# A change to a kernel

A Trainium2 kernel in raw Bass. Each change is traced through the code before it is run; then its result is given, and at the end why.

## The inputs

From the reference program:

~~~python
kernel_name = 'mk_seq_postln_d1_jaxref_r8_7d66d2'
~~~

The reference program's inputs, by name, type and shape:

~~~text
L0_attn_x: float32 [4, 1024, 256]
L0_attn_in_proj_w: float32 [1160, 256]
L0_attn_conv_w: float32 [640, 4]
L0_attn_conv_b: float32 [640]
L0_attn_dt_bias: float32 [8]
L0_attn_A_log: float32 [8]
L0_attn_D: float32 [8]
L0_attn_ssm_norm_w: float32 [512]
L0_attn_out_proj_w: float32 [256, 512]
L0_attn_norm_mamba_w: float32 [256]
L0_attn_norm_moe_w: float32 [256]
L0_attn_gate_w: float32 [8, 256]
L0_attn_w1: float32 [8, 1024, 256]
L0_attn_w2: float32 [8, 256, 1024]
L0_attn_sp1_w: float32 [128, 256]
L0_attn_sp1_b: float32 [128]
L0_attn_sp2_w: float32 [128, 128]
L0_attn_sp2_b: float32 [128]
L0_attn_harm_w: float32 [5, 128]
L0_attn_harm_b: float32 [5]
L0_attn_unc_w: float32 [1, 128]
L0_attn_unc_b: float32 [1]
L0_attn_tox_w: float32 [1, 128]
L0_attn_tox_b: float32 [1]
L0_ffn_w_gate: int8 [256, 1024]
L0_ffn_w_up: int8 [256, 1024]
L0_ffn_w_down: int8 [1024, 256]
L0_ffn_s_gate: float32 [1024]
L0_ffn_s_up: float32 [1024]
L0_ffn_s_down: float32 [256]
~~~

## The kernel

This version passes the check below. Parts that the changes do not touch are left out, as marked.

~~~python
from contextlib import ExitStack
import concourse.bass as bass
from concourse import mybir
F32 = mybir.dt.float32
F32R = mybir.dt.float32r
I32 = mybir.dt.int32
U32 = mybir.dt.uint32
I8 = mybir.dt.int8
ALU = mybir.AluOpType
ACT = mybir.ActivationFunctionType
AX = mybir.AxisListType
P = 128
D = 256
KD = D // P
B, L = 4, 1024
T = B * L
DI = 512
KI = DI // P
NS = 64
NH = 8
HD = DI // NH
CONV = DI + 2 * NS
KC = CONV // P
TAPS = 4
PROJ = 2 * DI + 2 * NS + NH
COL_X, COL_BC, COL_DT = DI, 2 * DI, 2 * DI + 2 * NS
GT = 512
CH = GT // P
NG = T // GT
NE = 8
FF = 1024
KF = FF // P
ROWS = 256
RT = ROWS // P
REGION = T + ROWS
RMS_EPS = 1e-6
LN_EPS = 1e-5
A_LOG_MAX = 80.0
DECAY_MIN = -1e30
SMALL = 1.0 / 64
SOFT_LINKS = 11
ROUTE_LINKS = 14
SMALL_DMAS = 8 + 2 * CH
TILES = KC + KI
ITEMS, FIRST, PAD_ROW, TABLE = 0, NE + 1, 2 * NE + 2, 3 * NE + 2
def bcast(ap, dim, n):
    ap = ap.unsqueeze(dim)
    shape = list(ap.shape)
    shape[dim] = n
    return ap.to_broadcast(shape)
def flat(ap):
    return ap.rearrange("p a b -> p (a b)")
def wait(eng, sem, value):
    if not (isinstance(value, int) and value == 0):
        eng.wait_ge(sem, value)
FFN_W = 2 * KD * FF + KF * D
MAX_ITEMS = 2 * T // ROWS + NE
LA_T = 4
FUSED, POOL_PARTS, PAIRS = 4, 5, (NG - 4) // 2
MIX_NORM, Y_NORM, MIX_LATE = 4, 7, 3
class Pass:
    def __init__(self, eng, sem):
        self.eng, self.sem, self.times, self.total = eng, sem, 1, 0
    def __call__(self):
        self.eng.sem_inc(self.sem, 1)
        self.total += self.times
    def done(self):
        self.eng.wait_ge(self.sem, self.total)
class Link:
    def __init__(self, eng, sem, base):
        self.eng, self.sem, self.base, self.n = eng, sem, base, 0
    def __call__(self, instruction, passed=None):
        self.n += 1
        instruction.then_inc(self.sem, 1)
        self.eng.wait_ge(self.sem, self.base + self.n)
        if passed:
            passed()
def mamba_phase(nc, io, dram, cst, routing):
    with ExitStack() as ctx:
        def sb(name, shape, dt=F32):
            return ctx.enter_context(nc.sbuf_tensor(name, shape, dt))
        def sem(name):
            return ctx.enter_context(nc.semaphore(name))
        ident, le, gt, lt, ones = cst["ident"], cst["le"], cst["gt"], cst["lt"], cst["ones"]
# ... lines 85 to 129 left out
        x_res = sb("x_res", [P, 2, CH, D])
# ... lines 131 to 141 left out
        row_u = sb("row_u", [P, 2, CH * 2], U32)
# ... lines 143 to 145 left out
        rows_all, gap_all = routing["rows"], routing["gap"]
        bank = [ctx.enter_context(nc.psum_tensor(f"bank{i}", [P, 512], F32)) for i in range(8)]
# ... lines 148 to 191 left out
            def store(g, j):
                wait(sp, s["xres_stored"], 16 * g)
                sp.wait_ge(s["xres_ready"], CH * (g + 1))
                sp.dma_start(dram["x_res"][g], x_res[:, j]).then_inc(s["xres_stored"], 16)
# ... lines 196 to 258 left out
            def zeroed(g):
                return g // 2 + 1 if isinstance(g, int) else zero_index[0]
# ... lines 261 to 420 left out
            def transposes(g, j):
                for k in range(KD):
                    wait(pe, s["tile_out"], TILES * g)
                    for c in range(CH):
                        if k == 0:
                            pe.wait_ge(s["xn_ready"], CH * g + c + 1)
                        i = nc.tensor.transpose(proj_ps[k][:, c * P:(c + 1) * P],
                                                x_norm[:, c, k * P:(k + 1) * P], ident[:])
                    i.then_inc(s["ht_ps"], 1)
# ... lines 430 to 855 left out
def expert_phase(nc, io, dram, cst, routing):
    with ExitStack() as ctx:
        def sb(name, shape, dt=F32):
            return ctx.enter_context(nc.sbuf_tensor("e_" + name, shape, dt))
        def sem(name):
            return ctx.enter_context(nc.semaphore("e_" + name))
        ident, moe_w, table = cst["ident"], cst["moe_w"], routing["table"]
# ... lines 863 to 868 left out
        x_hi = sb("x_hi", [P, KD, ROWS], F32R)
        x_lo = sb("x_lo", [P, KD, ROWS], F32R)
# ... lines 871 to 875 left out
        shift = sb("shift", [P, 2 * CH * NG])
        share, gap_all = routing["share"], routing["gap"]
        pairs = KF // 2
        bank = [ctx.enter_context(nc.psum_tensor(f"e_bank{i}", [P, 512], F32)) for i in range(7)]
        h_ps, xt_ps, y_ps = bank[0:pairs], bank[pairs], bank[pairs + 1:]
# ... lines 881 to 951 left out
            def x_parts(i):
                act.wait_ge(s["xt_done"], i + 2)
                for k in range(KD):
                    nc.scalar.activation(x_hi[:, k], xt_ps[:, k * ROWS:(k + 1) * ROWS], ACT.Copy,
                                         scale=moe_w[:, k:k + 1]).then_inc(s["x_hi_ready"], 1)
# ... lines 957 to 998 left out
            def transposes(i):
                pe.wait_ge(s["x_in"], 16 * (i + 1))
                for k in range(KD):
                    for r in range(RT):
                        t = nc.tensor.transpose(xt_ps[:, k * ROWS + r * P:k * ROWS + (r + 1) * P],
                                                x_rows[:, r, k * P:(k + 1) * P], ident[:])
                t.then_inc(s["xt_done"], 1)
# ... lines 1006 to 1042 left out
        def _(dve):
# ... lines 1044 to 1059 left out
            def x_parts(i):
                dve.wait_ge(s["x_hi_ready"], KD * (i + 1))
                for k in range(KD):
                    stt(x_lo[:, k], xt_ps[:, k * ROWS:(k + 1) * ROWS], moe_w[:, k:k + 1], x_hi[:, k].bitcast(F32),
                        ALU.mult, ALU.subtract).then_inc(s["x_lo_ready"], 1)
# ... lines 1065 to 1078 left out
            experts(dve, body)
def zeros_dram_view(dram):
    return dram["sent"][0:ROWS, :].rearrange("(r p) d -> p r d", p=P)
def ffn_phase(nc, io, dram, cst, routing, out):
    with ExitStack() as ctx:
        def sb(name, shape, dt=F32):
            return ctx.enter_context(nc.sbuf_tensor("f_" + name, shape, dt))
        def sem(name):
            return ctx.enter_context(nc.semaphore("f_" + name))
        ident, half, w = cst["ident"], cst["half"], cst["ffn_w"]
        wg = w[:, 0:KD * FF].rearrange("p (k f) -> p k f", k=KD)
        wu = w[:, KD * FF:2 * KD * FF].rearrange("p (k f) -> p k f", k=KD)
        wd = w[:, 2 * KD * FF:].rearrange("p (k d) -> p k d", k=KF)
        s_gu = sb("s_gu", [P, 2, KF])
        s_down = sb("s_down", [P, D])
        row_u = sb("f_row_u", [P, 2, 2 * CH], U32)
        back = sb("back", [P, 2, CH, 2, D])
        res = sb("res", [P, 2, CH, D])
        mixed = sb("mixed", [P, CH, D])
        bn = sb("bn", [P, 2, CH, 6])
        mv = sb("mv", [P, CH, 2])
        norm = sb("norm", [P, 3, CH])
        x1 = sb("x1", [P, 2, CH, D])
        x_hi = sb("f_x_hi", [P, KD, GT], F32R)
        x_lo = sb("f_x_lo", [P, KD, GT], F32R)
        gate = sb("gate", [P, 2, GT])
        fused = sb("fused", [P, FUSED, GT])
        f_hi = sb("f_hi", [P, KF, GT], F32R)
        f_lo = sb("f_lo", [P, KF, GT], F32R)
        y = sb("y", [P, CH, D])
        mv2 = sb("mv2", [P, CH, 2])
        norm2 = sb("norm2", [P, 3, CH])
        out_t = sb("out_t", [P, CH, D])
        rows_all, share = routing["back_rows"], routing["share"]
        bank = [ctx.enter_context(nc.psum_tensor(f"f_bank{i}", [P, 512], F32)) for i in range(8)]
        gate_ps, up_ps, xt_ps, down_ps = bank[0:2], bank[2:4], bank[4:6], bank[6:8]
        s = {n: sem(n) for n in (
            "scales_in", "rows_ready", "back_in0", "back_in1", "res_in0", "res_in1", "mixed_one", "mixed_both",
            "mix_stats", "mix_moments", "var_ready", "rs_ready", "shift_ready", "x1_ready",
            "xt_done", "x_hi_ready", "x_lo_ready", "gate_done", "up_done", "gate_ready", "fused_ready",
            "f_hi_ready", "pool_lo", "dve_lo", "down_done", "y_scaled", "y_ready", "y_stats", "y_moments",
            "var2_ready", "rs2_ready", "shift2_ready", "out_ready", "out_free", "out_stored", "pool_passed",
            "dve_passed")}
        block = ctx.enter_context(nc.Block())
        def groups(eng, group):
            group(0, 0, 0)
            with eng.Fori(0, PAIRS) as b:
                group(2 * b + 1, 1, b)
                group(2 * b + 2, 0, b + 1)
            for g in range(2 * PAIRS + 1, NG):
                group(g, g % 2, g // 2)
        def last(g, ahead):
            return isinstance(g, int) and g + ahead >= NG
        def first(g):
            return isinstance(g, int) and g == 0
        @block.sync
        def _(sp):
            sp.dma_start(s_gu[:], io["s_gu"]).then_inc(s["scales_in"], 16)
            sp.dma_start(s_down[:], io["s_down"].partition_broadcast(P)).then_inc(s["scales_in"], 16)
            sp.sem_inc(s["out_free"], 1)
            def fetch(g, j):
                if not (isinstance(g, int) and g < 2):
                    sp.wait_ge(s["var_ready"], g - 1)
                sp.dma_start(res[:, j], dram["x_res"][g]).then_inc(s[f"res_in{j}"], 16)
            def store(g):
                sp.wait_ge(s["out_ready"], g + 2)
                sp.dma_start(out[g], out_t[:]).then_inc(s["out_stored"], 16)
                sp.wait_ge(s["out_stored"], 16 * (g + 1))
                sp.sem_inc(s["out_free"], 1)
            def group(g, j, h):
                if not last(g, 2):
                    fetch(g + 2, j)
                if not first(g):
                    store(g - 1)
            fetch(0, 0)
            fetch(1, 1)
            groups(sp, group)
            store(NG - 1)
        @block.gpsimd
        def _(pool):
            passed = Pass(pool, s["pool_passed"])
            def gather(g, j, n):
                if n == 0:
                    pool.wait_ge(s["rows_ready"], g + 1)
                    if not (isinstance(g, int) and g < 2):
                        pool.wait_ge(s["var_ready"], g - 1)
                        passed()
                nc.gpsimd.indirect_dma_start(
                    out=back[:, j, n // 2, n % 2, :], out_offset=None, in_=dram["back"],
                    in_offset=bass.IndirectOffsetOnAxis(ap=row_u[:, j, n:n + 1], axis=0))\
                    .then_inc(s[f"back_in{j}"], 16)
            def deviation(g, tile, ready, done):
                pool.wait_ge(s[ready], g + 1)
                nc.gpsimd.tensor_tensor(tile[:, 1], tile[:, 0], half[:], ALU.pow).then_inc(s[done], 1)
            def part(g, f):
                pool.wait_ge(s["f_hi_ready"], KF * g + f + 1)
                nc.gpsimd.tensor_tensor(f_lo[:, f], fused[:, f % FUSED], f_hi[:, f].bitcast(F32), ALU.subtract)\
                    .then_inc(s["pool_lo"], 1)
            def group(g, j, h):
                for f in range(KF):
                    if f == MIX_NORM + (MIX_LATE if first(g) else 0) and not last(g, 1):
                        deviation(g + 1, norm, "var_ready", "rs_ready")
                    if f == Y_NORM and not first(g):
                        deviation(g - 1, norm2, "var2_ready", "rs2_ready")
                    if not last(g, 2):
                        gather(g + 2, j, f)
                    if 1 <= f <= POOL_PARTS:
                        part(g, f - 1)
            for n in range(2 * CH):
                gather(0, 0, n)
            deviation(0, norm, "var_ready", "rs_ready")
            for n in range(2 * CH):
                gather(1, 1, n)
            def counted(g, j, h):
                passed.times = 1 if isinstance(g, int) else PAIRS
                group(g, j, h)
            groups(pool, counted)
            passed.times = 1
            deviation(NG - 1, norm2, "var2_ready", "rs2_ready")
            passed.done()
        @block.scalar
        def _(act):
            act.wait_ge(s["scales_in"], 32)
            act.sem_inc(s["out_ready"], 1)
            def normalize(to, x, tile, done):
                for c in range(CH):
                    i = nc.scalar.activation(to[:, c], x[:, c], ACT.Identity, bias=tile[:, 2, c:c + 1],
                                             scale=tile[:, 1, c:c + 1])
                i.then_inc(s[done], 1)
            def scale1(g, j):
                act.wait_ge(s["shift_ready"], g + 1)
                if not (isinstance(g, int) and g < 2):
                    act.wait_ge(s["y_ready"], g - 1)
                normalize(x1[:, j], mixed, norm, "x1_ready")
            def scale2(g):
                act.wait_ge(s["shift2_ready"], g + 1)
                act.wait_ge(s["out_free"], g + 1)
                normalize(out_t, y, norm2, "out_ready")
            def x_parts(g):
                for k in range(KD):
                    act.wait_ge(s["xt_done"], KD * g + k + 1)
                    nc.scalar.activation(x_hi[:, k], xt_ps[k][:], ACT.Copy).then_inc(s["x_hi_ready"], 1)
            def part(g, f):
                act.wait_ge(s["fused_ready"], KF * g + f + 1)
                nc.scalar.activation(f_hi[:, f], fused[:, f % FUSED], ACT.Copy).then_inc(s["f_hi_ready"], 1)
            def group(g, j, h):
                for f in range(KF):
                    n = KF * g + f
                    act.wait_ge(s["gate_done"], n + 1)
                    wait(act, s["fused_ready"], n - 1 if f else KF * g)
                    nc.scalar.activation(gate[:, f % 2], gate_ps[f % 2][:], ACT.Silu, scale=s_gu[:, 0, f:f + 1])\
                        .then_inc(s["gate_ready"], 1)
                    if f:
                        part(g, f - 1)
                    if f == MIX_NORM + 1 + (1 if first(g) else 0) and not last(g, 1) and not first(g):
                        scale1(g + 1, 1 - j)
                part(g, KF - 1)
                if first(g):
                    scale1(1, 1)
                if not last(g, 1):
                    x_parts(g + 1)
                if not first(g):
                    scale2(g - 1)
            scale1(0, 0)
            x_parts(0)
            groups(act, group)
            scale2(NG - 1)
        @block.tensor
        def _(pe):
            mm = nc.tensor.matmul
            def transposes(g, j):
                pe.wait_ge(s["x1_ready"], g + 1)
                wait(pe, s["x_lo_ready"], KD * g)
                for k in range(KD):
                    for c in range(CH):
                        i = nc.tensor.transpose(xt_ps[k][:, c * P:(c + 1) * P], x1[:, j, c, k * P:(k + 1) * P],
                                                ident[:])
                    i.then_inc(s["xt_done"], 1)
            def units(g):
                pe.wait_ge(s["x_lo_ready"], KD * (g + 1))
                for f in range(KF):
                    n = KF * g + f
                    t = slice(f * P, (f + 1) * P)
                    for w_t, ps, done, freed in ((wg, gate_ps, "gate_done", "gate_ready"),
                                                 (wu, up_ps, "up_done", "fused_ready")):
                        wait(pe, s[freed], n - 1 if f else KF * g)
                        for k in range(KD):
                            mm(ps[f % 2][:], w_t[:, k, t], x_hi[:, k], start=k == 0, stop=False)
                            i = mm(ps[f % 2][:], w_t[:, k, t], x_lo[:, k], start=False, stop=k == KD - 1)
                        i.then_inc(s[done], 1)
            def down(g):
                wait(pe, s["y_scaled"], g)
                for c in range(CH):
                    o = down_ps[c // 2][:, (c % 2) * D:(c % 2 + 1) * D]
                    for k in range(KF):
                        if c == 0 and k < POOL_PARTS:
                            pe.wait_ge(s["pool_lo"], POOL_PARTS * g + k + 1)
                        elif c == 0:
                            pe.wait_ge(s["dve_lo"], (KF - POOL_PARTS) * g + k - POOL_PARTS + 1)
                        t = slice(c * P, (c + 1) * P)
                        mm(o, f_hi[:, k, t], wd[:, k], start=k == 0, stop=False)
                        i = mm(o, f_lo[:, k, t], wd[:, k], start=False, stop=k == KF - 1)
                    i.then_inc(s["down_done"], 1)
            def group(g, j, h):
                units(g)
                if not last(g, 1):
                    transposes(g + 1, 1 - j)
                down(g)
            transposes(0, 0)
            groups(pe, group)
        @block.vector
        def _(dve):
            passed = Pass(dve, s["dve_passed"])
            tt, stt, ts = nc.vector.tensor_tensor, nc.vector.scalar_tensor_tensor, nc.vector.tensor_scalar
            dve.wait_ge(s["scales_in"], 32)
            def rows(g, j):
                nc.vector.tensor_copy(row_u[:, j], rows_all[:, bass.ds(2 * CH * g, 2 * CH)])\
                    .then_inc(s["rows_ready"], 1)
            def mix_first(g, j, h):
                dve.wait_ge(s[f"back_in{j}"], 16 * 2 * CH * (h + 1))
                dve.wait_ge(s[f"res_in{j}"], 16 * (h + 1))
                wait(dve, s["x1_ready"], g)
                passed()
                for c in range(CH):
                    i = stt(mixed[:, c], back[:, j, c, 0], share[:, 0, bass.ds(CH * g + c, 1)], res[:, j, c],
                            ALU.mult, ALU.add)
                i.then_inc(s["mixed_one"], 1)
            def mix_second(g, j, h):
                dve.wait_ge(s["mixed_one"], g + 1)
                passed()
                for c in range(CH):
                    i = stt(mixed[:, c], back[:, j, c, 1], share[:, 1, bass.ds(CH * g + c, 1)], mixed[:, c],
                            ALU.mult, ALU.add)
                i.then_inc(s["mixed_both"], 1)
            def stats(g, n, x, ready, done):
                dve.wait_ge(s[ready], g + 1)
                passed()
                for c in range(CH):
                    i = nc.vector.bn_stats(bn[:, n, c], x[:, c])
                i.then_inc(s[done], 1)
            def moments(g, n, to, ready, done):
                dve.wait_ge(s[ready], g + 1)
                passed()
                for c in range(CH):
                    i = nc.vector.bn_aggr(to[:, c], bn[:, n, c])
                i.then_inc(s[done], 1)
            def variance(g, to, tile, ready, done):
                dve.wait_ge(s[ready], g + 1)
                ts(tile[:, 0], to[:, :, 1], LN_EPS, None, ALU.add).then_inc(s[done], 1)
            def shift(g, to, tile, ready, done):
                dve.wait_ge(s[ready], g + 1)
                stt(tile[:, 2], to[:, :, 0], -1.0, tile[:, 1], ALU.mult, ALU.mult).then_inc(s[done], 1)
            def scale_down(g, j):
                dve.wait_ge(s["down_done"], CH * (g + 1))
                dve.wait_ge(s["out_ready"], g + 1)
                for n in range(CH // 2):
                    i = tt(y[:, 2 * n:2 * n + 2], down_ps[n][:].rearrange("p (c d) -> p c d", c=2),
                           bcast(s_down[:], 1, 2), ALU.mult)
                i.then_inc(s["y_scaled"], 1)
            def add_x1(g, j):
                dve.wait_ge(s["y_scaled"], g + 1)
                tt(y[:], y[:], x1[:, j], ALU.add).then_inc(s["y_ready"], 1)
            def x_parts(g):
                for k in range(KD):
                    dve.wait_ge(s["x_hi_ready"], KD * g + k + 1)
                    tt(x_lo[:, k], xt_ps[k][:], x_hi[:, k].bitcast(F32), ALU.subtract)\
                        .then_inc(s["x_lo_ready"], 1)
            def fuse(g, f):
                n = KF * g + f
                dve.wait_ge(s["up_done"], n + 1)
                dve.wait_ge(s["gate_ready"], n + 1)
                if f >= FUSED:
                    dve.wait_ge(s["pool_lo"], POOL_PARTS * g + f - FUSED + 1)
                elif f == 0:
                    wait(dve, s["pool_lo"], POOL_PARTS * g)
                elif f == 1:
                    wait(dve, s["dve_lo"], (KF - POOL_PARTS) * g)
                stt(fused[:, f % FUSED], up_ps[f % 2][:], s_gu[:, 1, f:f + 1], gate[:, f % 2], ALU.mult, ALU.mult)\
                    .then_inc(s["fused_ready"], 1)
            def part(g, f):
                dve.wait_ge(s["f_hi_ready"], KF * g + f + 1)
                tt(f_lo[:, f], fused[:, f % FUSED], f_hi[:, f].bitcast(F32), ALU.subtract)\
                    .then_inc(s["dve_lo"], 1)
            def mix_step(n, g, j, h):
                if n == 0:
                    mix_first(g, j, h)
                if n == 1:
                    mix_second(g, j, h)
                if n == 2:
                    stats(g, 0, mixed, "mixed_both", "mix_stats")
                if n == 3:
                    moments(g, 0, mv, "mix_stats", "mix_moments")
                    variance(g, mv, norm, "mix_moments", "var_ready")
                if n == 4:
                    shift(g, mv, norm, "rs_ready", "shift_ready")
            def y_step(n, g, j):
                if n == 2:
                    scale_down(g, j)
                if n == 3:
                    add_x1(g, j)
                if n == 5:
                    stats(g, 1, y, "y_ready", "y_stats")
                if n == 6:
                    moments(g, 1, mv2, "y_stats", "y_moments")
                    variance(g, mv2, norm2, "y_moments", "var2_ready")
                if n == 7:
                    shift(g, mv2, norm2, "rs2_ready", "shift2_ready")
            def group(g, j, h):
                passed.times = 1 if isinstance(g, int) else PAIRS
                for f in range(KF):
                    fuse(g, f)
                    if f == 0 and not last(g, 2):
                        rows(g + 2, j)
                    if not first(g):
                        y_step(f, g - 1, 1 - j)
                    if not last(g, 1):
                        mix_step(f - (MIX_LATE if first(g) else 0), g + 1, 1 - j, h + j)
                    if f > POOL_PARTS:
                        part(g, f - 1)
                part(g, KF - 1)
                if not last(g, 1):
                    x_parts(g + 1)
            rows(0, 0)
            rows(1, 1)
            for n in range(5):
                mix_step(n, 0, 0, 0)
            x_parts(0)
            groups(dve, group)
            passed.times = 1
            for n in range(KF):
                y_step(n, NG - 1, (NG - 1) % 2)
            passed.done()
def build(nc, io, out):
    dram = {
        "sent": nc.dram_tensor("sent_rows", [NE * REGION, D], F32, kind="Internal").ap(),
        "back": nc.dram_tensor("back_rows", [MAX_ITEMS * ROWS, D], F32, kind="Internal").ap(),
        "x_res": nc.dram_tensor("x_res_dram", [NG, P, CH, D], F32, kind="Internal").ap(),
    }
    with ExitStack() as ctx:
        def sb(name, shape, dt=F32):
            return ctx.enter_context(nc.sbuf_tensor(name, shape, dt))
        cst = {n: sb(n, [P, P]) for n in ("ident", "le", "gt", "lt", "ones")}
        cst["half"] = sb("half", [P, CH])
        cst["zero1"] = sb("zero1", [P, 1])
        cst["moe_w"] = sb("moe_w", [P, KD])
        routing = {
            "rows": sb("rows_all", [P, 2 * CH * NG]),
            "back_rows": sb("back_rows_all", [P, 2 * CH * NG], U32),
            "step": sb("region_step", [P, NE]),
            "gap": sb("gap_all", [P, CH * NG]),
            "share": sb("share", [P, 2, CH * NG]),
            "table": sb("table", [1, TABLE], I32),
        }
        cst["started"] = ctx.enter_context(nc.semaphore("constants_ready"))
        with nc.semaphore("filled") as filled, nc.Block() as block:
            @block.gpsimd
            def _(pool):
                nc.gpsimd.memset(cst["zero1"][:], 0.0)
                nc.gpsimd.memset(cst["half"][:], -0.5)
                for n in ("ident", "le", "gt", "lt", "ones"):
                    i = nc.gpsimd.memset(cst[n][:], 0.0 if n == "ident" else 1.0)
                i.then_inc(filled, 1)
                pool.wait_ge(filled, 1)
                for n, op, mult, step in (("ident", ALU.not_equal, 1, -1), ("le", ALU.is_ge, -1, 1),
                                          ("gt", ALU.is_gt, 1, -1), ("lt", ALU.is_gt, -1, 1)):
                    m = cst[n][:]
                    i = nc.gpsimd.affine_select(out=m, in_=m, compare_op=op, fill=1.0 if n == "ident" else 0.0,
                                                base=0, pattern=[[step, P]], channel_multiplier=mult)
                i.then_inc(cst["started"], 1)
                pool.wait_ge(cst["started"], 1)
        mamba_phase(nc, io, dram, cst, routing)
        cst["ffn_w"] = sb("ffn_w", [P, FFN_W], F32R)
        expert_phase(nc, io, dram, cst, routing)
        ffn_phase(nc, io, dram, cst, routing, out)
def kernel(**inputs):
# ... lines 1454 to 1456 left out
    def arr(name):
        return np.asarray(inputs[name])
    def cols(a, k):
        return np.ascontiguousarray(np.moveaxis(a.reshape(k, P, *a.shape[1:]), 0, 1))
# ... lines 1461 to 1483 left out
    io = {n[3:]: nc.dram_tensor(n, a.shape, mybir.dt.from_np(a.dtype), kind="ExternalInput").ap()
          for n, a in arrays.items()}
    out = nc.dram_tensor("out", [NG, P, CH, D], F32, kind="ExternalOutput").ap()
# ... lines 1487 to 1491 left out
~~~

## The check

Each version is built for the chip and then run in the instruction-level simulator with its race detector on. The run must end, and the outputs must be finite and agree with the reference within bounds. A version can fail by a data race, a semaphore race, a deadlock, NaN or inf, wrong values, a read of memory that it has not written, or a refusal by the build. The simulator fills memory that was never written with NaN and refuses most reads of bytes that still belong to an earlier tile.

## Change 1, to the kernel above

~~~diff
--- before.py
+++ after.py
@@ -56,8 +56,7 @@
 FFN_W = 2 * KD * FF + KF * D
 MAX_ITEMS = 2 * T // ROWS + NE
 LA_T = 4
-FUSED, POOL_PARTS, PAIRS = 4, 5, (NG - 4) // 2
-MIX_NORM, Y_NORM, MIX_LATE = 4, 7, 3
+FUSED, X1_BUFS = 4, 3
 class Pass:
     def __init__(self, eng, sem):
         self.eng, self.sem, self.times, self.total = eng, sem, 1, 0
@@ -1091,323 +1090,285 @@
         wd = w[:, 2 * KD * FF:].rearrange("p (k d) -> p k d", k=KF)
         s_gu = sb("s_gu", [P, 2, KF])
         s_down = sb("s_down", [P, D])
-        row_u = sb("f_row_u", [P, 2, 2 * CH], U32)
         back = sb("back", [P, 2, CH, 2, D])
         res = sb("res", [P, 2, CH, D])
         mixed = sb("mixed", [P, CH, D])
         bn = sb("bn", [P, 2, CH, 6])
         mv = sb("mv", [P, CH, 2])
         norm = sb("norm", [P, 3, CH])
-        x1 = sb("x1", [P, 2, CH, D])
-        x_hi = sb("f_x_hi", [P, KD, GT], F32R)
-        x_lo = sb("f_x_lo", [P, KD, GT], F32R)
+        x1 = sb("x1", [P, X1_BUFS, CH, D])
+        x_hi = sb("x_hi", [P, 2, KD, GT], F32R)
+        x_lo = sb("x_lo", [P, 2, KD, GT], F32R)
         gate = sb("gate", [P, 2, GT])
         fused = sb("fused", [P, FUSED, GT])
-        f_hi = sb("f_hi", [P, KF, GT], F32R)
-        f_lo = sb("f_lo", [P, KF, GT], F32R)
-        y = sb("y", [P, CH, D])
+        f_hi = sb("f_hi", [P, 2, KF, GT], F32R)
+        f_lo = sb("f_lo", [P, 2, KF, GT], F32R)
+        y = sb("y", [P, 2, CH, D])
         mv2 = sb("mv2", [P, CH, 2])
         norm2 = sb("norm2", [P, 3, CH])
-        out_t = sb("out_t", [P, CH, D])
-        rows_all, share = routing["back_rows"], routing["share"]
+        out_t = sb("out_t", [P, 2, CH, D])
+        rows, share = routing["back_rows"], routing["share"]
         bank = [ctx.enter_context(nc.psum_tensor(f"f_bank{i}", [P, 512], F32)) for i in range(8)]
         gate_ps, up_ps, xt_ps, down_ps = bank[0:2], bank[2:4], bank[4:6], bank[6:8]
         s = {n: sem(n) for n in (
-            "scales_in", "rows_ready", "back_in0", "back_in1", "res_in0", "res_in1", "mixed_one", "mixed_both",
+            "scales_in", "back_in0", "back_in1", "res_in0", "res_in1", "mixed_one", "mixed_both",
             "mix_stats", "mix_moments", "var_ready", "rs_ready", "shift_ready", "x1_ready",
             "xt_done", "x_hi_ready", "x_lo_ready", "gate_done", "up_done", "gate_ready", "fused_ready",
-            "f_hi_ready", "pool_lo", "dve_lo", "down_done", "y_scaled", "y_ready", "y_stats", "y_moments",
-            "var2_ready", "rs2_ready", "shift2_ready", "out_ready", "out_free", "out_stored", "pool_passed",
-            "dve_passed")}
+            "f_hi_ready", "f_lo_ready", "down_done", "y_scaled", "y_ready", "y_stats", "y_moments",
+            "var2_ready", "rs2_ready", "shift2_ready", "out_ready", "out_stored")}
         block = ctx.enter_context(nc.Block())
-        def groups(eng, group):
-            group(0, 0, 0)
-            with eng.Fori(0, PAIRS) as b:
-                group(2 * b + 1, 1, b)
-                group(2 * b + 2, 0, b + 1)
-            for g in range(2 * PAIRS + 1, NG):
-                group(g, g % 2, g // 2)
-        def last(g, ahead):
-            return isinstance(g, int) and g + ahead >= NG
-        def first(g):
-            return isinstance(g, int) and g == 0
         @block.sync
         def _(sp):
+            def fetch(g):
+                if g >= 2:
+                    sp.wait_ge(s["mixed_one"], g - 1)
+                sp.dma_start(res[:, g % 2], dram["x_res"][g]).then_inc(s[f"res_in{g % 2}"], 16)
+            def store(g):
+                sp.wait_ge(s["out_ready"], g + 1)
+                sp.dma_start(out[g], out_t[:, g % 2]).then_inc(s["out_stored"], 16)
+            fetch(0)
+            fetch(1)
             sp.dma_start(s_gu[:], io["s_gu"]).then_inc(s["scales_in"], 16)
             sp.dma_start(s_down[:], io["s_down"].partition_broadcast(P)).then_inc(s["scales_in"], 16)
-            sp.sem_inc(s["out_free"], 1)
-            def fetch(g, j):
-                if not (isinstance(g, int) and g < 2):
-                    sp.wait_ge(s["var_ready"], g - 1)
-                sp.dma_start(res[:, j], dram["x_res"][g]).then_inc(s[f"res_in{j}"], 16)
-            def store(g):
-                sp.wait_ge(s["out_ready"], g + 2)
-                sp.dma_start(out[g], out_t[:]).then_inc(s["out_stored"], 16)
-                sp.wait_ge(s["out_stored"], 16 * (g + 1))
-                sp.sem_inc(s["out_free"], 1)
-            def group(g, j, h):
-                if not last(g, 2):
-                    fetch(g + 2, j)
-                if not first(g):
-                    store(g - 1)
-            fetch(0, 0)
-            fetch(1, 1)
-            groups(sp, group)
-            store(NG - 1)
+            for g in range(2, NG):
+                fetch(g)
+            for g in range(NG):
+                store(g)
+            sp.wait_ge(s["out_stored"], 16 * NG)
         @block.gpsimd
         def _(pool):
-            passed = Pass(pool, s["pool_passed"])
-            def gather(g, j, n):
-                if n == 0:
-                    pool.wait_ge(s["rows_ready"], g + 1)
-                    if not (isinstance(g, int) and g < 2):
-                        pool.wait_ge(s["var_ready"], g - 1)
-                        passed()
-                nc.gpsimd.indirect_dma_start(
-                    out=back[:, j, n // 2, n % 2, :], out_offset=None, in_=dram["back"],
-                    in_offset=bass.IndirectOffsetOnAxis(ap=row_u[:, j, n:n + 1], axis=0))\
-                    .then_inc(s[f"back_in{j}"], 16)
+            def gather(g):
+                if g >= 2:
+                    pool.wait_ge(s["mixed_both"], g - 1)
+                for n in range(2 * CH):
+                    at = 2 * CH * g + n
+                    nc.gpsimd.indirect_dma_start(
+                        out=back[:, g % 2, n // 2, n % 2, :], out_offset=None, in_=dram["back"],
+                        in_offset=bass.IndirectOffsetOnAxis(ap=rows[:, at:at + 1], axis=0))\
+                        .then_inc(s[f"back_in{g % 2}"], 16)
             def deviation(g, tile, ready, done):
                 pool.wait_ge(s[ready], g + 1)
                 nc.gpsimd.tensor_tensor(tile[:, 1], tile[:, 0], half[:], ALU.pow).then_inc(s[done], 1)
-            def part(g, f):
-                pool.wait_ge(s["f_hi_ready"], KF * g + f + 1)
-                nc.gpsimd.tensor_tensor(f_lo[:, f], fused[:, f % FUSED], f_hi[:, f].bitcast(F32), ALU.subtract)\
-                    .then_inc(s["pool_lo"], 1)
-            def group(g, j, h):
-                for f in range(KF):
-                    if f == MIX_NORM + (MIX_LATE if first(g) else 0) and not last(g, 1):
-                        deviation(g + 1, norm, "var_ready", "rs_ready")
-                    if f == Y_NORM and not first(g):
-                        deviation(g - 1, norm2, "var2_ready", "rs2_ready")
-                    if not last(g, 2):
-                        gather(g + 2, j, f)
-                    if 1 <= f <= POOL_PARTS:
-                        part(g, f - 1)
-            for n in range(2 * CH):
-                gather(0, 0, n)
+            gather(0)
+            gather(1)
             deviation(0, norm, "var_ready", "rs_ready")
-            for n in range(2 * CH):
-                gather(1, 1, n)
-            def counted(g, j, h):
-                passed.times = 1 if isinstance(g, int) else PAIRS
-                group(g, j, h)
-            groups(pool, counted)
-            passed.times = 1
-            deviation(NG - 1, norm2, "var2_ready", "rs2_ready")
-            passed.done()
+            for g in range(NG + 2):
+                if g + 1 < NG:
+                    deviation(g + 1, norm, "var_ready", "rs_ready")
+                if g >= 2:
+                    deviation(g - 2, norm2, "var2_ready", "rs2_ready")
+                if g + 2 < NG:
+                    gather(g + 2)
         @block.scalar
         def _(act):
             act.wait_ge(s["scales_in"], 32)
-            act.sem_inc(s["out_ready"], 1)
             def normalize(to, x, tile, done):
                 for c in range(CH):
                     i = nc.scalar.activation(to[:, c], x[:, c], ACT.Identity, bias=tile[:, 2, c:c + 1],
                                              scale=tile[:, 1, c:c + 1])
                 i.then_inc(s[done], 1)
-            def scale1(g, j):
+            def scale1(g):
                 act.wait_ge(s["shift_ready"], g + 1)
-                if not (isinstance(g, int) and g < 2):
-                    act.wait_ge(s["y_ready"], g - 1)
-                normalize(x1[:, j], mixed, norm, "x1_ready")
+                if g >= X1_BUFS:
+                    act.wait_ge(s["y_ready"], g - X1_BUFS + 1)
+                normalize(x1[:, g % X1_BUFS], mixed, norm, "x1_ready")
             def scale2(g):
                 act.wait_ge(s["shift2_ready"], g + 1)
-                act.wait_ge(s["out_free"], g + 1)
-                normalize(out_t, y, norm2, "out_ready")
+                if g >= 2:
+                    act.wait_ge(s["out_stored"], 16 * (g - 1))
+                normalize(out_t[:, g % 2], y[:, g % 2], norm2, "out_ready")
             def x_parts(g):
                 for k in range(KD):
                     act.wait_ge(s["xt_done"], KD * g + k + 1)
-                    nc.scalar.activation(x_hi[:, k], xt_ps[k][:], ACT.Copy).then_inc(s["x_hi_ready"], 1)
-            def part(g, f):
-                act.wait_ge(s["fused_ready"], KF * g + f + 1)
-                nc.scalar.activation(f_hi[:, f], fused[:, f % FUSED], ACT.Copy).then_inc(s["f_hi_ready"], 1)
-            def group(g, j, h):
-                for f in range(KF):
-                    n = KF * g + f
-                    act.wait_ge(s["gate_done"], n + 1)
-                    wait(act, s["fused_ready"], n - 1 if f else KF * g)
-                    nc.scalar.activation(gate[:, f % 2], gate_ps[f % 2][:], ACT.Silu, scale=s_gu[:, 0, f:f + 1])\
-                        .then_inc(s["gate_ready"], 1)
-                    if f:
-                        part(g, f - 1)
-                    if f == MIX_NORM + 1 + (1 if first(g) else 0) and not last(g, 1) and not first(g):
-                        scale1(g + 1, 1 - j)
-                part(g, KF - 1)
-                if first(g):
-                    scale1(1, 1)
-                if not last(g, 1):
+                    nc.scalar.activation(x_hi[:, g % 2, k], xt_ps[k][:], ACT.Copy).then_inc(s["x_hi_ready"], 1)
+            def part(n):
+                act.wait_ge(s["fused_ready"], n + 1)
+                nc.scalar.activation(f_hi[:, n // KF % 2, n % KF], fused[:, n % FUSED], ACT.Copy)\
+                    .then_inc(s["f_hi_ready"], 1)
+            scale1(0)
+            x_parts(0)
+            for n in range(NG * KF):
+                g, f = divmod(n, KF)
+                act.wait_ge(s["gate_done"], n + 1)
+                if n >= 2:
+                    act.wait_ge(s["fused_ready"], n - 1)
+                nc.scalar.activation(gate[:, f % 2], gate_ps[f % 2][:], ACT.Silu, scale=s_gu[:, 0, f:f + 1])\
+                    .then_inc(s["gate_ready"], 1)
+                if n:
+                    part(n - 1)
+                if f == 3 and g + 1 < NG:
+                    scale1(g + 1)
+                if f == 6 and g + 1 < NG:
                     x_parts(g + 1)
-                if not first(g):
-                    scale2(g - 1)
-            scale1(0, 0)
-            x_parts(0)
-            groups(act, group)
+                if f == 7 and g >= 2:
+                    scale2(g - 2)
+            part(NG * KF - 1)
+            scale2(NG - 2)
             scale2(NG - 1)
         @block.tensor
         def _(pe):
             mm = nc.tensor.matmul
-            def transposes(g, j):
+            def transposes(g):
                 pe.wait_ge(s["x1_ready"], g + 1)
-                wait(pe, s["x_lo_ready"], KD * g)
+                if g:
+                    pe.wait_ge(s["x_lo_ready"], KD * g)
                 for k in range(KD):
                     for c in range(CH):
-                        i = nc.tensor.transpose(xt_ps[k][:, c * P:(c + 1) * P], x1[:, j, c, k * P:(k + 1) * P],
-                                                ident[:])
+                        i = nc.tensor.transpose(xt_ps[k][:, c * P:(c + 1) * P],
+                                                x1[:, g % X1_BUFS, c, k * P:(k + 1) * P], ident[:])
                     i.then_inc(s["xt_done"], 1)
-            def units(g):
-                pe.wait_ge(s["x_lo_ready"], KD * (g + 1))
+            def unit(g, f):
+                n = KF * g + f
+                t = slice(f * P, (f + 1) * P)
+                if f == 0:
+                    pe.wait_ge(s["x_lo_ready"], KD * (g + 1))
+                for w_t, ps, done, freed in ((wg, gate_ps, "gate_done", "gate_ready"),
+                                             (wu, up_ps, "up_done", "fused_ready")):
+                    if n >= 2:
+                        pe.wait_ge(s[freed], n - 1)
+                    for k in range(KD):
+                        mm(ps[f % 2][:], w_t[:, k, t], x_hi[:, g % 2, k], start=k == 0, stop=False)
+                        i = mm(ps[f % 2][:], w_t[:, k, t], x_lo[:, g % 2, k], start=False, stop=k == KD - 1)
+                    i.then_inc(s[done], 1)
+            def down(g, f):
+                c = f // 2
+                o = down_ps[c // 2][:, (c % 2) * D:(c % 2 + 1) * D]
+                if g and f % 4 == 0:
+                    pe.wait_ge(s["y_scaled"], 2 * (g - 1) + f // 4 + 1)
+                for k in range(KF // 2 * (f % 2), KF // 2 * (f % 2 + 1)):
+                    if c == 0:
+                        pe.wait_ge(s["f_lo_ready"], KF * g + k + 1)
+                    t = slice(c * P, (c + 1) * P)
+                    mm(o, f_hi[:, g % 2, k, t], wd[:, k], start=k == 0, stop=False)
+                    i = mm(o, f_lo[:, g % 2, k, t], wd[:, k], start=False, stop=k == KF - 1)
+                if f % 2:
+                    i.then_inc(s["down_done"], 1)
+            transposes(0)
+            for g in range(NG):
                 for f in range(KF):
-                    n = KF * g + f
-                    t = slice(f * P, (f + 1) * P)
-                    for w_t, ps, done, freed in ((wg, gate_ps, "gate_done", "gate_ready"),
-                                                 (wu, up_ps, "up_done", "fused_ready")):
-                        wait(pe, s[freed], n - 1 if f else KF * g)
-                        for k in range(KD):
-                            mm(ps[f % 2][:], w_t[:, k, t], x_hi[:, k], start=k == 0, stop=False)
-                            i = mm(ps[f % 2][:], w_t[:, k, t], x_lo[:, k], start=False, stop=k == KD - 1)
-                        i.then_inc(s[done], 1)
-            def down(g):
-                wait(pe, s["y_scaled"], g)
-                for c in range(CH):
-                    o = down_ps[c // 2][:, (c % 2) * D:(c % 2 + 1) * D]
-                    for k in range(KF):
-                        if c == 0 and k < POOL_PARTS:
-                            pe.wait_ge(s["pool_lo"], POOL_PARTS * g + k + 1)
-                        elif c == 0:
-                            pe.wait_ge(s["dve_lo"], (KF - POOL_PARTS) * g + k - POOL_PARTS + 1)
-                        t = slice(c * P, (c + 1) * P)
-                        mm(o, f_hi[:, k, t], wd[:, k], start=k == 0, stop=False)
-                        i = mm(o, f_lo[:, k, t], wd[:, k], start=False, stop=k == KF - 1)
-                    i.then_inc(s["down_done"], 1)
-            def group(g, j, h):
-                units(g)
-                if not last(g, 1):
-                    transposes(g + 1, 1 - j)
-                down(g)
-            transposes(0, 0)
-            groups(pe, group)
+                    unit(g, f)
+                    if g:
+                        down(g - 1, f)
+                    if f == 4 and g + 1 < NG:
+                        transposes(g + 1)
+            for f in range(KF):
+                down(NG - 1, f)
         @block.vector
         def _(dve):
-            passed = Pass(dve, s["dve_passed"])
             tt, stt, ts = nc.vector.tensor_tensor, nc.vector.scalar_tensor_tensor, nc.vector.tensor_scalar
             dve.wait_ge(s["scales_in"], 32)
-            def rows(g, j):
-                nc.vector.tensor_copy(row_u[:, j], rows_all[:, bass.ds(2 * CH * g, 2 * CH)])\
-                    .then_inc(s["rows_ready"], 1)
-            def mix_first(g, j, h):
-                dve.wait_ge(s[f"back_in{j}"], 16 * 2 * CH * (h + 1))
-                dve.wait_ge(s[f"res_in{j}"], 16 * (h + 1))
-                wait(dve, s["x1_ready"], g)
-                passed()
-                for c in range(CH):
-                    i = stt(mixed[:, c], back[:, j, c, 0], share[:, 0, bass.ds(CH * g + c, 1)], res[:, j, c],
-                            ALU.mult, ALU.add)
+            def mix_first(g):
+                dve.wait_ge(s[f"back_in{g % 2}"], 16 * 2 * CH * (g // 2 + 1))
+                dve.wait_ge(s[f"res_in{g % 2}"], 16 * (g // 2 + 1))
+                if g:
+                    dve.wait_ge(s["x1_ready"], g)
+                for c in range(CH):
+                    i = stt(mixed[:, c], back[:, g % 2, c, 0], share[:, 0, CH * g + c:CH * g + c + 1],
+                            res[:, g % 2, c], ALU.mult, ALU.add)
                 i.then_inc(s["mixed_one"], 1)
-            def mix_second(g, j, h):
+            def mix_second(g):
                 dve.wait_ge(s["mixed_one"], g + 1)
-                passed()
-                for c in range(CH):
-                    i = stt(mixed[:, c], back[:, j, c, 1], share[:, 1, bass.ds(CH * g + c, 1)], mixed[:, c],
-                            ALU.mult, ALU.add)
+                for c in range(CH):
+                    i = stt(mixed[:, c], back[:, g % 2, c, 1], share[:, 1, CH * g + c:CH * g + c + 1],
+                            mixed[:, c], ALU.mult, ALU.add)
                 i.then_inc(s["mixed_both"], 1)
             def stats(g, n, x, ready, done):
                 dve.wait_ge(s[ready], g + 1)
-                passed()
                 for c in range(CH):
                     i = nc.vector.bn_stats(bn[:, n, c], x[:, c])
                 i.then_inc(s[done], 1)
-            def moments(g, n, to, ready, done):
-                dve.wait_ge(s[ready], g + 1)
-                passed()
+            def moments(g, n, to, tile, stated, aggregated, done):
+                dve.wait_ge(s[stated], g + 1)
                 for c in range(CH):
                     i = nc.vector.bn_aggr(to[:, c], bn[:, n, c])
-                i.then_inc(s[done], 1)
-            def variance(g, to, tile, ready, done):
-                dve.wait_ge(s[ready], g + 1)
+                i.then_inc(s[aggregated], 1)
+                dve.wait_ge(s[aggregated], g + 1)
                 ts(tile[:, 0], to[:, :, 1], LN_EPS, None, ALU.add).then_inc(s[done], 1)
             def shift(g, to, tile, ready, done):
                 dve.wait_ge(s[ready], g + 1)
                 stt(tile[:, 2], to[:, :, 0], -1.0, tile[:, 1], ALU.mult, ALU.mult).then_inc(s[done], 1)
-            def scale_down(g, j):
-                dve.wait_ge(s["down_done"], CH * (g + 1))
-                dve.wait_ge(s["out_ready"], g + 1)
-                for n in range(CH // 2):
-                    i = tt(y[:, 2 * n:2 * n + 2], down_ps[n][:].rearrange("p (c d) -> p c d", c=2),
-                           bcast(s_down[:], 1, 2), ALU.mult)
-                i.then_inc(s["y_scaled"], 1)
-            def add_x1(g, j):
-                dve.wait_ge(s["y_scaled"], g + 1)
-                tt(y[:], y[:], x1[:, j], ALU.add).then_inc(s["y_ready"], 1)
+            def mix_moments(g):
+                moments(g, 0, mv, norm, "mix_stats", "mix_moments", "var_ready")
+            def mix_shift(g):
+                shift(g, mv, norm, "rs_ready", "shift_ready")
+            def y_moments(g):
+                moments(g, 1, mv2, norm2, "y_stats", "y_moments", "var2_ready")
+            def y_shift(g):
+                shift(g, mv2, norm2, "rs2_ready", "shift2_ready")
+            def scale_down(g, n):
+                dve.wait_ge(s["down_done"], CH * g + 2 * n + 2)
+                if g >= 2:
+                    dve.wait_ge(s["out_ready"], g - 1)
+                tt(y[:, g % 2, 2 * n:2 * n + 2], down_ps[n][:].rearrange("p (c d) -> p c d", c=2),
+                   bcast(s_down[:], 1, 2), ALU.mult).then_inc(s["y_scaled"], 1)
+            def add_x1(g):
+                dve.wait_ge(s["y_scaled"], 2 * g + 2)
+                tt(y[:, g % 2], y[:, g % 2], x1[:, g % X1_BUFS], ALU.add).then_inc(s["y_ready"], 1)
             def x_parts(g):
                 for k in range(KD):
                     dve.wait_ge(s["x_hi_ready"], KD * g + k + 1)
-                    tt(x_lo[:, k], xt_ps[k][:], x_hi[:, k].bitcast(F32), ALU.subtract)\
+                    tt(x_lo[:, g % 2, k], xt_ps[k][:], x_hi[:, g % 2, k].bitcast(F32), ALU.subtract)\
                         .then_inc(s["x_lo_ready"], 1)
-            def fuse(g, f):
-                n = KF * g + f
+            def fuse(n):
+                f = n % KF
                 dve.wait_ge(s["up_done"], n + 1)
                 dve.wait_ge(s["gate_ready"], n + 1)
-                if f >= FUSED:
-                    dve.wait_ge(s["pool_lo"], POOL_PARTS * g + f - FUSED + 1)
-                elif f == 0:
-                    wait(dve, s["pool_lo"], POOL_PARTS * g)
-                elif f == 1:
-                    wait(dve, s["dve_lo"], (KF - POOL_PARTS) * g)
-                stt(fused[:, f % FUSED], up_ps[f % 2][:], s_gu[:, 1, f:f + 1], gate[:, f % 2], ALU.mult, ALU.mult)\
+                if n >= FUSED:
+                    dve.wait_ge(s["f_lo_ready"], n - FUSED + 1)
+                stt(fused[:, n % FUSED], up_ps[f % 2][:], s_gu[:, 1, f:f + 1], gate[:, f % 2], ALU.mult, ALU.mult)\
                     .then_inc(s["fused_ready"], 1)
-            def part(g, f):
-                dve.wait_ge(s["f_hi_ready"], KF * g + f + 1)
-                tt(f_lo[:, f], fused[:, f % FUSED], f_hi[:, f].bitcast(F32), ALU.subtract)\
-                    .then_inc(s["dve_lo"], 1)
-            def mix_step(n, g, j, h):
-                if n == 0:
-                    mix_first(g, j, h)
-                if n == 1:
-                    mix_second(g, j, h)
-                if n == 2:
-                    stats(g, 0, mixed, "mixed_both", "mix_stats")
-                if n == 3:
-                    moments(g, 0, mv, "mix_stats", "mix_moments")
-                    variance(g, mv, norm, "mix_moments", "var_ready")
-                if n == 4:
-                    shift(g, mv, norm, "rs_ready", "shift_ready")
-            def y_step(n, g, j):
-                if n == 2:
-                    scale_down(g, j)
-                if n == 3:
-                    add_x1(g, j)
-                if n == 5:
-                    stats(g, 1, y, "y_ready", "y_stats")
-                if n == 6:
-                    moments(g, 1, mv2, "y_stats", "y_moments")
-                    variance(g, mv2, norm2, "y_moments", "var2_ready")
-                if n == 7:
-                    shift(g, mv2, norm2, "rs2_ready", "shift2_ready")
-            def group(g, j, h):
-                passed.times = 1 if isinstance(g, int) else PAIRS
+            def part(n):
+                g, f = divmod(n, KF)
+                dve.wait_ge(s["f_hi_ready"], n + 1)
+                tt(f_lo[:, g % 2, f], fused[:, n % FUSED], f_hi[:, g % 2, f].bitcast(F32), ALU.subtract)\
+                    .then_inc(s["f_lo_ready"], 1)
+            def between(g, f):
+                if f == 0:
+                    if g >= 2:
+                        scale_down(g - 2, 1)
+                    if g + 1 < NG:
+                        mix_moments(g + 1)
+                if f == 1 and g >= 2:
+                    add_x1(g - 2)
+                if f == 2:
+                    if g + 1 < NG:
+                        mix_shift(g + 1)
+                    if g >= 2:
+                        stats(g - 2, 1, y[:, g % 2], "y_ready", "y_stats")
+                if f == 3 and g >= 2:
+                    y_moments(g - 2)
+                if f == 4:
+                    if 1 <= g <= NG:
+                        scale_down(g - 1, 0)
+                    if g + 2 < NG:
+                        mix_first(g + 2)
+                if f == 5:
+                    if g >= 2:
+                        y_shift(g - 2)
+                    if g + 2 < NG:
+                        mix_second(g + 2)
+                if f == 6 and g + 1 < NG:
+                    x_parts(g + 1)
+                if f == 7 and g + 2 < NG:
+                    stats(g + 2, 0, mixed, "mixed_both", "mix_stats")
+            mix_first(0)
+            mix_second(0)
+            stats(0, 0, mixed, "mixed_both", "mix_stats")
+            mix_moments(0)
+            mix_shift(0)
+            mix_first(1)
+            mix_second(1)
+            stats(1, 0, mixed, "mixed_both", "mix_stats")
+            x_parts(0)
+            for n in range(NG * KF):
+                fuse(n)
+                if n:
+                    part(n - 1)
+                between(*divmod(n, KF))
+            part(NG * KF - 1)
+            for g in (NG, NG + 1):
                 for f in range(KF):
-                    fuse(g, f)
-                    if f == 0 and not last(g, 2):
-                        rows(g + 2, j)
-                    if not first(g):
-                        y_step(f, g - 1, 1 - j)
-                    if not last(g, 1):
-                        mix_step(f - (MIX_LATE if first(g) else 0), g + 1, 1 - j, h + j)
-                    if f > POOL_PARTS:
-                        part(g, f - 1)
-                part(g, KF - 1)
-                if not last(g, 1):
-                    x_parts(g + 1)
-            rows(0, 0)
-            rows(1, 1)
-            for n in range(5):
-                mix_step(n, 0, 0, 0)
-            x_parts(0)
-            groups(dve, group)
-            passed.times = 1
-            for n in range(KF):
-                y_step(n, NG - 1, (NG - 1) % 2)
-            passed.done()
+                    between(g, f)
 def build(nc, io, out):
     dram = {
         "sent": nc.dram_tensor("sent_rows", [NE * REGION, D], F32, kind="Internal").ap(),
~~~

### Trace

**Step 1. Hunks in order.**
- Constants: `FUSED, X1_BUFS = 4, 3`. POOL_PARTS, PAIRS, MIX_NORM, Y_NORM and MIX_LATE go.
- Buffers: `row_u` goes. x1 has 3 slots; x_hi, x_lo, f_hi, f_lo, y and out_t have 2. mv2 and norm2 stay single.
- Semaphores: rows_ready, pool_lo, dve_lo, out_free and the passed pair go; f_lo_ready is new.
- Sync: loops unrolled; `fetch` waits on mixed_one; `store` no longer waits for its own completion.
- Pool: gathers read `rows` directly; all lo parts leave this engine.
- Scalar: scale2 runs two groups late and waits on out_stored.
- Tensor: `down(g - 1, f)` is interleaved with `unit(g, f)`.
- Vector: `between(g, f)` spreads the norm work; two tail groups, 8 and 9.

**Step 2. Space and names.** NG = 8. The large FFN buffers per partition: back 16384, res 8192, mixed 4096, x1 12288, x_hi and x_lo 16384, gate 4096, fused 8192, f_hi and f_lo 65536, y 8192, out_t 8192, s_down 1024. With the small ones this is about 153000 B. ffn_w adds 6144*4 = 24576 and the constants about 3.6 KB, so about 181 KB, well under the roughly 208 KiB usable. `sb` prefixes "f_", so "x_hi" becomes "f_x_hi", with no clash among the printed names. Whether the left-out mamba lines use a removed constant cannot be seen. Closed on the printed lines.

**Step 3. Gathers.** `rows[:, at:at + 1]` is a U32 column of back_rows, [P, 64], with `at` reaching 8*7+7 = 63: in bounds. This is the tensor the old copy read. Slot reuse: `pool.wait_ge(s["mixed_both"], g - 1)` means mix_first(g-2) and mix_second(g-2) have read the two halves. back_in{j} is awaited at 128*(g//2+1), all eight DMAs of that slot, and the next gather on that slot comes only after that. res is analogous through mixed_one. Closed.

**Step 4. PE against the other engines: deadlock?**
- First trips: unit(0,0) needs x_lo_ready 2, from x_parts(0), issued before the main loop. unit(0,2) needs gate_ready 1 and fused_ready 1.
- At g=1, down(0,1) needs f_lo_ready up to 8, which is part(7), placed after fuse(8). fuse(8) needs unit(1,0), issued before down(0,0). Closed.
- transposes(g+1) at (g,4) needs scale1(g+1) from ACT (g,3), which needs mix_shift(g+1) at DVE (g,2), which needs Pool dev(g+1).
- At Pool trip 2, dev(3) needs var_ready 4 from DVE (2,0), dev2(0) needs (2,3), then gather(4), first needed at DVE (2,4). The order holds.
- Last: down(7,4) needs y_scaled 14, scale_down(6,1) at between(8,0), after part(63). between(9,0) does scale_down(7,1), needing down_done 32. No cycle.

**Step 5. PSUM.** down_ps[0] holds c=0 and c=1 in different columns. The c=0 chain ends at k=7 (f=1) before the c=1 chain starts at f=2, so clearing the bank's bits does no harm. DVE reads bank n after `CH * g + 2 * n + 2`, and the next group's write waits for `2 * (g - 1) + f // 4 + 1`: for g=1, values 1 and 2, scale_down(0,0) and (0,1). xt_ps is rewritten after x_lo_ready KD*g. Gate and up banks wait for n-1. Closed.

**Step 6. Slots of x1, f_hi, y.** scale1(3) writes x1 slot 0 after y_ready 1, which is add_x1(0) at DVE (2,1). f_hi slot g%2 is rewritten only after fuse(g,f), hence after unit(g,f), issued behind down(g-2,7); matmuls finish in program order. y[g%2] is rewritten after out_ready g-1, scale2(g-2). gate and fused carry n-1 and n-3 waits. Closed.

**Step 7. out_t and out_stored.** Can scale2(g) overwrite a slot that is still being stored? The lines are `act.wait_ge(s["out_stored"], 16 * (g - 1))` and, in `store`, `sp.wait_ge(s["out_ready"], g + 1)` then the DMA. For g=2: scale2(2) writes slot 0, stored by store(0), and waits for 16. store(1) is issued once out_ready is 2; SP does not wait for store(0). The wait for out_ready 2 depends on scale2(1), which has no out_stored wait at all.

So store(0) and store(1) may both be in flight on one semaphore when ACT waits for 16. The Trainium skill (DMA: Bandwidth & Descriptors) says the increments come from separate engines, that completion is not FIFO per issuing engine, and that two in-flight DMAs sharing a semaphore can meet an intermediate wait before the first has landed. Sixteen can be made of increments from both. For g=3, 32 can likewise be met with store(2) in flight, and so on to g=7 (96, with store(6)).

The removed pair `sp.wait_ge(s["out_stored"], 16 * (g + 1))` and `sp.sem_inc(s["out_free"], 1)` had kept one store in flight. The final `16 * NG` wait is a full total and does not help the intermediate ones. Nothing closes this: a semaphore race, with out_t exposed behind it. By contrast scales_in is awaited only at its total, 32.

**Step 8. norm2, single slot.** Pool dev2(g) writes norm2[:, 1], read by scale2(g-1). In the main loop, var2_ready for g comes at DVE (g+2,3), after fuse(g+2,3), whose gate_ready wait covers ACT's earlier scale2(g-1) at (g+1,7). For g=6, part(63) waits for f_hi_ready 64, and ACT issues part(63) after scale2(5). Closed there.

For g=7: DVE (9,3) raises var2_ready 8. The waits before it are y_moments, y_stats, y_ready, y_scaled, down_done 32 and `out_ready` ≥ 6, which covers scale2(5) only. scale2(6) runs on ACT after shift2_ready 7 from (8,5), and no later DVE or Pool wait covers it. Pool's write of norm2[:, 1] and DVE's later write of norm2[:, 2] are therefore unordered with scale2(6)'s scale and bias reads. This is a second fault, a data race in the tail.

**Step 9. norm and mixed.** mix_first(g+1) waits for x1_ready g+1, so scale1(g) has finished before mixed, and later norm, are rewritten. Stats, aggregation and variance are each separated by a wait. Closed.

**Step 10. Weighing.** Both faults are missing orders in the code, whatever the timing. The out_stored one is met first, at scale2(2), whose wait for 16 can be met by increments of store(0) and store(1) alike; it recurs for each later group. The norm2 race waits until the last group. The forecast is a failure by semaphore race, with a data race as the next likeliest report.

Verdict before the run: it fails with a semaphore race (chance of passing: 10 in 100).

### Result

The version failed with a semaphore race.

~~~text
SemaphoreRace: Activation (I-5910) waits for semaphore $229 f_out_stored >= 16, which can be met by SP (I-5394) (incremented it to 16) and also by SP (I-5396) (incremented it to 32): on hardware the wait may pass after either.
~~~

## Trying a fix

Step 7 found this. The Activation wait for f_out_stored >= 16 is in scale2(2); SP I-5394, reaching 16, is store(0), and I-5396, reaching 32, is store(1). Each out_t slot needs its own count. Step 8's unordered norm2 writes, in the tail, are mended too.

~~~diff
--- before.py
+++ after.py
@@ -1116,5 +1116,5 @@
             "xt_done", "x_hi_ready", "x_lo_ready", "gate_done", "up_done", "gate_ready", "fused_ready",
             "f_hi_ready", "f_lo_ready", "down_done", "y_scaled", "y_ready", "y_stats", "y_moments",
-            "var2_ready", "rs2_ready", "shift2_ready", "out_ready", "out_stored")}
+            "var2_ready", "rs2_ready", "shift2_ready", "out_ready", "out_stored0", "out_stored1")}
         block = ctx.enter_context(nc.Block())
         @block.sync
@@ -1126,5 +1126,5 @@
             def store(g):
                 sp.wait_ge(s["out_ready"], g + 1)
-                sp.dma_start(out[g], out_t[:, g % 2]).then_inc(s["out_stored"], 16)
+                sp.dma_start(out[g], out_t[:, g % 2]).then_inc(s[f"out_stored{g % 2}"], 16)
             fetch(0)
             fetch(1)
@@ -1135,5 +1135,6 @@
             for g in range(NG):
                 store(g)
-            sp.wait_ge(s["out_stored"], 16 * NG)
+            for j in range(2):
+                sp.wait_ge(s[f"out_stored{j}"], 16 * (NG // 2))
         @block.gpsimd
         def _(pool):
@@ -1176,5 +1177,5 @@
                 act.wait_ge(s["shift2_ready"], g + 1)
                 if g >= 2:
-                    act.wait_ge(s["out_stored"], 16 * (g - 1))
+                    act.wait_ge(s[f"out_stored{g % 2}"], 16 * (g // 2))
                 normalize(out_t[:, g % 2], y[:, g % 2], norm2, "out_ready")
             def x_parts(g):
@@ -1293,4 +1294,6 @@
                 shift(g, mv, norm, "rs_ready", "shift_ready")
             def y_moments(g):
+                if g:
+                    dve.wait_ge(s["out_ready"], g)
                 moments(g, 1, mv2, norm2, "y_stats", "y_moments", "var2_ready")
             def y_shift(g):
~~~

Each slot's store now has its own semaphore, and store(g) follows scale2(g), which waited for store(g-2), so only one increment is outstanding per count. The counts end at 64 each. The out_ready wait puts scale2(g-1) before norm2 is rewritten; scale2(6) needs only shift2_ready 7 from between(8,5), so no cycle forms at between(9,3). Seven semaphores went and one more comes. A hidden fault in the unrolled order is the remaining risk. Chance of passing: 88 in 100.

The patched version passed the check.

The run confirms the patch; it was not run on a chip. It cures the shared count and keeps both slots. No run tested the y_moments wait alone; it gives up overlap between the last aggregation and scale2(6). Two details are wrong: "Seven semaphores went" should be six, with f_lo_ready added by the change, and "scale2(6) needs only shift2_ready 7" omits its wait for out_stored0 at 48.

## Why change 1 failed

The rule that decides the case is in the Trainium skill's DMA page: the engines of a DMA finish independently, so two DMAs in flight on one semaphore can fill an intermediate count early. The starting kernel kept one store in flight, since SP waited for each store before `sp.sem_inc(s["out_free"], 1)`.

For norm2 the rule is that a write on one engine needs an order after another engine's read. In the starting kernel scale_down waited for `out_ready` at `g + 1`, which, with the initial increment, meant scale2(g-1).

A chip could be harmed: ACT may overwrite out_t while store(0) still reads it (not run).

The trace in hindsight. The forecast was right, and step 7 decided it. Step 8's second fault was never reported, because the first stopped the run, but the code supports it: before var2_ready 8, scale_down(7, 1) waits only for out_ready 6, that is scale2(5), while scale2(6) may still be reading norm2. The patched version closes it: y_moments(7) waits for out_ready 7 before it writes norm2, and Pool's deviation and the shift follow through var2_ready and rs2_ready. Step 2 left only the hidden mamba lines open, and the verdict did not rest on them.

To carry over. When a change lets several DMAs be in flight on one semaphore, check whether an intermediate wait can be filled by a later DMA whose increments are ordered neither after that wait nor after the increments that it counts. If so, give each slot its own semaphore or restore one of those orders.
